# A change to a kernel

A Trainium2 kernel in raw Bass. Each change is traced through the code before it is run; then its result is given, and at the end why.

## The inputs

From the reference program:

~~~python
kernel_name = 'mk_adaln_d1_jaxref_r2_8c51b6'
~~~

The reference program's inputs, by name, type and shape:

~~~text
L0_attn_x: float32 [1, 8192, 512]
L0_attn_A: float32 [512, 16, 16]
L0_attn_Bm: float32 [512, 16]
L0_attn_Cm: float32 [512, 16]
L0_attn_Dm: float32 [512]
L0_attn_ln_w: float32 [512]
L0_attn_ln_b: float32 [512]
L0_attn_W_out: float32 [512, 512]
L0_attn_b_out: float32 [512]
L0_ffn_Win: float32 [512, 64]
L0_ffn_bin_: float32 [64]
L0_ffn_W1: float32 [64, 16]
L0_ffn_b1: float32 [64, 16]
L0_ffn_W2: float32 [64, 16]
L0_ffn_b2: float32 [64]
L0_ffn_Wout: float32 [64, 512]
L0_ffn_bout: float32 [512]
L0_c: float32 [1, 512]
L0_wmod: float32 [512, 3072]
~~~

## The kernel

This version passes the check below. Parts that the changes do not touch are left out, as marked.

~~~python
import numpy as np
import concourse.bass as bass
from concourse import mybir
from contextlib import ExitStack
P = 128
D = 512
T = 8192
NS = 16
L = P
# ... lines 10 to 26 stand in the diff
EPS = 1e-5
TPS = 4
NT = NC // TPS
TPU = 2
NU = NC // TPU
UW = TPU * P
XS = 8
FP = 2
LAG = 4
RELU_RING = 4
# ... lines 37 to 43 stand in the diff
                     Win_in, bin_in, W1_in, b1_in, W2_in, b2_in, Wout_in, bout_in, c_in, wmod_in, out):
    f32 = mybir.dt.float32
    bf16 = mybir.dt.bfloat16
    ALU = mybir.AluOpType
    ACT = mybir.ActivationFunctionType
    AX = mybir.AxisListType
    kscr = nc.dram_tensor("kernel_taps", [D, 2 * L], f32, kind="Internal").ap()
# ... lines 51 to 53 left out
    with ctx:
        def sb(name, shape, dt=f32):
            return ctx.enter_context(nc.sbuf_tensor(name, shape, dt))
        def sem(name):
# ... lines 58 to 69 stand in the diff
        mask8 = sb("mask8", [P, GC])
        par = sb("par", [P, 2])
        ST = sb("ST", [P, 3, NC])
        ccol = sb("ccol", [P, QB])
        DmT = sb("DmT", [P, QB])
        cbsb = sb("cbsb", [P, 2 * QB])
        lnwb = sb("lnwb", [P, 2 * QB])
        bs6 = sb("bs6", [P, 4, 6])
        half_neg = sb("half_neg", [P, 8])
# ... lines 79 to 106 stand in the diff
        part = C0[:, 1024:1280].bitcast(bf16)
        WoutN = C0[:, 1280:1792]
        WoutS = GB
        WinS = sb("WinS", [P, QB, M])
# ... lines 111 to 121 left out
        PS = ctx.enter_context(nc.psum_tensor("PS", [P, 8, 512], f32))
        def pv_ps(r):
            return PS[:, 2 * r:2 * r + 2, :].rearrange("p b (s w) -> p (b s) w", w=128)
        def w_ps(r):
            return PS[:, 4 + r, :].rearrange("p (g w) -> p g w", w=64)
        S = {}
# ... lines 128 to 136 left out
        ld_wm = [sem(f"ld_wm{j}") for j in range(6)]
        x_ld = [sem(f"x_ld{r}") for r in range(XR)]
        t_ld = [sem(f"t_ld{r}") for r in range(3)]
        xc_ld = [sem(f"xc_ld{r}") for r in range(XS)]
# ... lines 141 to 148 stand in the diff
            with nc.allow_non_contiguous_dma(reason="columns of a few hundred elements"):
                sp.dma_start(ccol[:, :], c_in[0].rearrange("(k p) -> p k", p=P)).then_inc(S["ld_c"], 16)
                sp.dma_start(bcn[0:64, :], Bm_in.rearrange("(g c) n -> g (c n)", c=GC)).then_inc(S["ld_bc"], 16)
                sp.dma_start(bcn[64:128, :], Cm_in.rearrange("(g c) n -> g (c n)", c=GC)).then_inc(S["ld_bc"], 16)
                wv = wmod_in.rearrange("(k p) n -> p k n", p=P)
                for i in range(2):
# ... lines 155 to 163 stand in the diff
                sp.dma_start(lnwb[:, QB:], lnb_in.rearrange("(k p) -> p k", p=P)).then_inc(S["ld_small"], 16)
            def load_x(c):
                if c >= XR:
                    sp.wait_ge(S["xh_r"], c - XR + 1)
                sp.dma_start(xst[:, c % XR, :], x_t[:, c, :]).then_inc(x_ld[c % XR], 16)
# ... lines 169 to 175 stand in the diff
                    sp.dma_start(b2row, bout_in.partition_broadcast(P)).then_inc(S["ld_w"], 16)
                    for r in range(2):
                        sp.dma_start(WoutN[64 * r:64 * r + 64, :], Wout_in).then_inc(S["ld_w"], 16)
                        for dst, src in ((W1c, W1_in), (b1c, b1_in), (W2c, W2_in)):
# ... lines 180 to 219 stand in the diff
                sp.wait_ge(S["x3_r"], TPU * (u + 1))
                sp.dma_start(out_t[:, u * TPU:(u + 1) * TPU, :], xr[b]).then_inc(x_st[b], 16)
                if u + XS < NU:
                    sp.wait_ge(x_st[b], 16 * (u // XS + 1))
# ... lines 224 to 227 left out
        def _(gp):
            nch = [0]
            def chain(ins):
                nch[0] += 1
                ins.then_inc(S["pchain"], 1)
                gp.wait_ge(S["pchain"], nch[0])
# ... lines 234 to 244 left out
            def rstd_of(var, mean, rstd, nmr, w, done):
                chain(gp.tensor_scalar(rstd, var, EPS, 0.0, ALU.add, ALU.add))
                chain(gp.tensor_tensor(rstd, rstd, half_neg[:, 0:w], ALU.pow))
                chain(gp.tensor_tensor(nmr, mean, rstd, ALU.mult))
                gp.tensor_scalar(nmr, nmr, -1.0, 0.0, ALU.mult, ALU.add).then_inc(done, 1)
            def scale_x(c):
                gp.wait_ge(S["xh_r"], c + 1)
# ... lines 252 to 289 stand in the diff
                    gp.wait_ge(S["yh_r"], TPS * (v - 1))
                rstd_of(mvy[:, :, 1], mvy[:, :, 0], sy[:, v % 2, 0, :], sy[:, v % 2, 1, :], TPS, S["yr_r"])
            def residual(u):
                gp.wait_ge(xc_ld[u % XS], 16 * (u // XS + 1))
# ... lines 294 to 315 left out
        def _(act):
# ... lines 317 to 320 left out
            act.wait_ge(S["bct_ev"], 1)
            def normalise_x(c):
                act.wait_ge(S["rst_r"], c // LNB + 1)
                if c == 0:
# ... lines 325 to 368 stand in the diff
                act.wait_ge(S["yr_r"], v + 1)
                if u >= 1:
                    act.wait_ge(S["ty_mm"], 2 * u)
                for t in range(TPU):
# ... lines 373 to 424 left out
        def _(dve):
            nch = [0]
            def chain(ins):
                nch[0] += 1
                ins.then_inc(S["dchain"], 1)
                dve.wait_ge(S["dchain"], nch[0])
# ... lines 431 to 436 left out
            def mod_rows(which):
                for i in which:
                    j = MOD_ORDER[i]
                    dve.wait_ge(S["mod_mm"], i + 1)
                    src = PS[:, 6 + i % 2, :]
                    if j == 1:
                        dve.tensor_scalar(CA1, src, 1.0, None, ALU.add).then_inc(S["mod_ev"], 1)
                    elif j == 0:
                        dve.tensor_copy(SA, src).then_inc(S["mod_ev"], 1)
                    elif j in (2, 5):
                        row = GA if j == 2 else GB
                        dve.tensor_scalar(sgn, src, 0.0, 2.0, ALU.is_ge, ALU.mult)
                        chain(dve.tensor_scalar(row, src, -1.0, 0.25, ALU.mult, ALU.max))
                        chain(dve.tensor_tensor(row, row, src, ALU.max))
                        ins = dve.scalar_tensor_tensor(out=row, in0=sgn, scalar=-1.0, in1=row, op0=ALU.add, op1=ALU.mult)
                        ins.then_inc(S["mod_ev"], 1)
                        dve.wait_ge(S["mod_ev"], i + 1)
                    elif j == 4:
                        dve.tensor_scalar(cbsb[:, 0:QB], src[:, 0:QB], 1.0, None, ALU.add).then_inc(S["mod_ev"], 1)
                    else:
                        dve.tensor_copy(cbsb[:, QB:], src[:, 0:QB]).then_inc(S["mod_ev"], 1)
            def stats_x(c):
                dve.wait_ge(x_ld[c % XR], 16 * (c // XR + 1))
                if c >= 4:
                    dve.wait_ge(S["bn_r"], c - 3)
                chain(dve.bn_stats(bs6[:, c % 4, :], xst[:, c % XR, :]))
                dve.bn_aggr(ST[:, 0:2, c], bs6[:, c % 4, :]).then_inc(S["bn_r"], 1)
# ... lines 464 to 528 stand in the diff
            for q in range(QB):
                dve.tensor_scalar(WinS[:, q, :], WinS[:, q, :], cbsb[:, q:q + 1], None, ALU.mult).then_inc(S["dchain"], 1)
            dve.tensor_tensor(b1row, b1row, SA, ALU.add).then_inc(S["dchain"], 1)
            dve.tensor_tensor(b2row, b2row, GB, ALU.mult).then_inc(S["dchain"], 1)
            dve.tensor_tensor(Grow, CA1, GA, ALU.mult).then_inc(S["dchain"], 1)
            nch[0] += 1 + QB + 3
            dve.wait_ge(S["dchain"], nch[0])
# ... lines 536 to 542 stand in the diff
                    chain(dve.tensor_copy(up, part))
                    if i == 0:
                        chain(dve.tensor_scalar(acc, up, ident[:, i:i + 1], None, ALU.mult))
                    else:
# ... lines 547 to 584 left out
            def ffn(p, hs):
                g = gS[:, p % 2, :]
                for h in hs:
# ... lines 588 to 593 left out
                    else:
                        dve.wait_ge(S["ffn_r"], n)
                        ins = dve.scalar_tensor_tensor(out=g, in0=rr[:, h % RELU_RING, :], scalar=W2c[:, h:h + 1],
# ... lines 597 to 623 left out
        def _(pe):
# ... lines 625 to 629 left out
            def mod_row(i):
# ... lines 631 to 633 left out
                if j in (3, 4):
                    for q in range(QB):
                        for k in range(QB):
                            mm = pe.matmul(PS[:, 6 + i % 2, q:q + 1], w[:, k, q * P:(q + 1) * P], ccol[:, k:k + 1],
                                           start=(k == 0), stop=(k == QB - 1))
                else:
                    for k in range(QB):
                        mm = pe.matmul(PS[:, 6 + i % 2, :], crep[:, k, :], w[:, k, :], start=(k == 0), stop=(k == QB - 1))
# ... lines 642 to 749 stand in the diff
            def t_y(u, b):
                pe.wait_ge(S["yh_r"], TPU * (u + 1))
                if u >= 1:
                    pe.wait_ge(S["gelu_r"], QB * (u - 1) + 2 * (b + 1))
                for q in (2 * b, 2 * b + 1):
                    for t in range(TPU):
                        i = (q % 2) * UW + t * P
                        mm = pe.transpose(PS[:, b, i:i + P], hatY[:, t, q * P:(q + 1) * P], ident[:, :])
# ... lines 758 to 768 left out
            def t_x(u, b):
# ... lines 770 to 772 left out
                for q in (2 * b, 2 * b + 1):
                    for t in range(TPU):
                        i = (q % 2) * UW + t * P
                        mm = pe.transpose(PS[:, 4, i:i + P], hatX[:, t, q * P:(q + 1) * P], ident[:, :])
                mm.then_inc(S["tx_mm"], 1)
            def s_prod(u):
# ... lines 779 to 781 left out
                for q in range(QB):
                    for a in range(2):
                        x = x2T[:, q, :].rearrange("p (t a i) -> p a t i", a=2, i=M)[:, a, :, :]
                        mm = pe.matmul(PS[M * a:M * a + M, 5, (u % FP) * P:(u % FP + 1) * P], WinS[:, q, :], x,
# ... lines 786 to 800 left out
            for u in range(NU + LAG):
# ... lines 802 to 813 left out
                    out1(u, 1, (0, 1))
                if 1 <= u <= NU:
                    t_x(u - 1, 1)
                if u < NU:
# ... lines 818 to 829 stand in the diff
def kernel(**inputs):
    import numpy as _np
    import concourse.bacc as _bacc
    from concourse import mybir as _mybir
# ... lines 834 to 844 left out
~~~

## The check

Each version is built for the chip and then run in the instruction-level simulator with its race detector on. The run must end, and the outputs must be finite and agree with the reference within bounds. A version can fail by a data race, a semaphore race, a deadlock, NaN or inf, wrong values, a read of memory that it has not written, or a refusal by the build. The simulator fills memory that was never written with NaN and refuses most reads of bytes that still belong to an earlier tile.

## Change 1, to the kernel above

~~~diff
--- before.py
+++ after.py
@@ -10,17 +10,17 @@
 NC = T // L
 GC = P // NS
 NG = D // GC
-HALVES = 2
-HG = NG // HALVES
-HD = D // HALVES
-OCT = HG // 8
+QRT = 4
+QG = NG // QRT
+OCT = QG // 8
 LEVELS = 7
 PW = L
 H0 = L - NC
 SCANS = 6
 STEPS = LEVELS * OCT
 SSTEPS = SCANS * OCT
-HSTEPS = STEPS + SSTEPS
+LN_STEPS = 2 * STEPS
+UNITS = QG // 4
 QB = D // P
 M = 64
 INNER = 16
@@ -37,7 +37,7 @@
 XR = 10
 LNB = 4
 LNA = 7
-MODE = 5
+MODE = 2
 BDR = 4
 QD = range(0, P, 2 * NS)
 def adaln_ssm_kernel(nc, x_in, A_in, Bm_in, Cm_in, Dm_in, lnw_in, lnb_in, Wo_in, bo_in,
@@ -58,12 +58,11 @@
             return ctx.enter_context(nc.semaphore(name))
         XY = sb("XY", [P, D, NC])
         A0 = sb("arenaA", [P, 8736])
-        PV = A0[:, 0:HG * 144].rearrange("p (g w) -> p g w", w=144)
-        WP = A0[:, 4608:4608 + HG * 129].rearrange("p (g w) -> p g w", w=129)
+        PV = A0[:, 0:2 * QG * 144].rearrange("p (r g w) -> p r g w", r=2, w=144)
+        WP = A0[:, 4608:4608 + 2 * QG * 129].rearrange("p (r g w) -> p r g w", r=2, w=129)
         C0 = sb("arenaC", [P, 8192])
         BDs = C0[:, 0:1024].rearrange("p (r g m) -> p r g m", r=BDR, g=8)
         BDTs = C0[:, 1024:2048].rearrange("p (r g m) -> p r g m", r=BDR, g=8)
-        UR = C0[:, 2048:3072]
         ROWS = sb("ROWS", [P, 4, D])
         ident = sb("ident", [P, P])
         bcs = sb("bcs", [P, 256])
@@ -79,28 +78,27 @@
         CA1, SA, GA, GB = (ROWS[:, i, :] for i in range(4))
         mean_x, rstd_x, nmr_x = (ST[:, i, :] for i in range(3))
         wm_first = XY[:, 0:2 * 4 * 8, :].rearrange("p (j k r) c -> p j k (r c)", j=2, k=4)
-        wm_later = C0[:, 6144:8192].rearrange("p (k n) -> p k n", k=4)
+        wm_later = C0[:, 4608:6656].rearrange("p (k n) -> p k n", k=4)
         crep = GB.rearrange("p (k m) -> p k m", k=4)
-        sgn = C0[:, 6144:6144 + D]
+        sgn = C0[:, 6656:6656 + D]
         bcn = bcs[:, 0:128]
         BCT = bcs[:, 128:256]
-        CM = UR[:, 0:256].rearrange("p (g c) -> p g c", c=GC)
-        ksb = UR[:, 256:512]
-        ktz = UR[:, 512:1024].rearrange("p (b w) -> p b w", b=2)
-        Uring = UR.rearrange("p (r w) -> p r w", r=2)
-        BDH = UR.rearrange("p (r h c) -> p r h c", r=2, h=GC)
-        Tring = C0[:, 3072:6144].rearrange("p (r h i) -> p r h i", r=3, h=GC)
-        xst = C0[:, 3072:3072 + XR * D].rearrange("p (r d) -> p r d", r=XR)
-        zT = A0[:, 0:2048].rearrange("p (r q t) -> p r q t", r=2, q=QB)
-        x2T = A0[:, 2048:3072].rearrange("p (q t) -> p q t", q=QB)
-        hatX = A0[:, 3072:4096].rearrange("p (t d) -> p t d", t=TPU)
-        rr = A0[:, 4096:5120].rearrange("p (r t) -> p r t", r=RELU_RING)
+        CM = C0[:, 2048:2176].rearrange("p (g c) -> p g c", c=GC)
+        ksb = C0[:, 2176:2304]
+        ktz = C0[:, 2304:2560]
+        Uring = C0[:, 2560:3584].rearrange("p (r w) -> p r w", r=2)
+        BDH = C0[:, 3584:4608].rearrange("p (r h c) -> p r h c", r=2, h=GC)
+        Tring = C0[:, 4608:7680].rearrange("p (r h i) -> p r h i", r=3, h=GC)
+        xst = C0[:, 2560:2560 + XR * D].rearrange("p (r d) -> p r d", r=XR)
+        WoT = A0[:, 0:2048].rearrange("p (q d) -> p q d", q=QB)
+        WoN = A0[:, 2048:4096].rearrange("p (o d) -> p o d", o=QB)
+        zT = A0[:, 2048:4096].rearrange("p (r q t) -> p r q t", r=2, q=QB)
+        x2T = A0[:, 4096:5120].rearrange("p (q t) -> p q t", q=QB)
+        hatX = A0[:, 5120:6144].rearrange("p (t d) -> p t d", t=TPU)
+        rr = A0[:, 6144:7168].rearrange("p (r t) -> p r t", r=RELU_RING)
+        hatY = A0[:, 7168:8192].rearrange("p (t d) -> p t d", t=TPU)
         gS = GA.rearrange("p (r t) -> p r t", r=2)
-        hatY = C0[:, 0:1024].rearrange("p (t d) -> p t d", t=TPU)
-        xr = [C0[:, 1024 * i:1024 * (i + 1)].rearrange("p (t d) -> p t d", t=TPU) for i in range(1, 6)]
-        xr += [A0[:, 1024 * i:1024 * (i + 1)].rearrange("p (t d) -> p t d", t=TPU) for i in range(5, 8)]
-        WoN = C0[:, 0:2048].rearrange("p (o d) -> p o d", o=QB)
-        WoT = C0[:, 6144:8192].rearrange("p (q d) -> p q d", q=QB)
+        xr = [C0[:, 1024 * i:1024 * (i + 1)].rearrange("p (t d) -> p t d", t=TPU) for i in range(XS)]
         Grow = CA1
         tmp = SA
         b1row, b2row = C0[:, 0:512], C0[:, 512:1024]
@@ -141,8 +139,28 @@
         x_st = [sem(f"x_st{r}") for r in range(XS)]
         MOD_ORDER = [1, 0, 4, 3, 2, 5]
         H_A, H_B = range(INNER // 2), range(INNER // 2, INNER)
-        def tiles_of(n):
-            return range(NC * n // STEPS, NC * (n + 1) // STEPS)
+        def tiles_of(j):
+            return range(NC * j // LN_STEPS, NC * (j + 1) // LN_STEPS)
+        def stage(q):
+            steps = ([("level", i) for i in range(STEPS)] if q >= 2 else []) + [("taps", 0), ("taps_t", 0)]
+            steps += [("input", i) for i in range(UNITS)] + [("scan", i) for i in range(SSTEPS)]
+            if q == QRT:
+                steps = [(None, 0)]
+            for m, (kind, i) in enumerate(steps):
+                outs = range(QG * m // len(steps), QG * (m + 1) // len(steps)) if q else ()
+                yield kind, q, i, [(q - 1) * QG + g for g in outs]
+        SCHEDULE = [("level", q, i, []) for q in range(2) for i in range(STEPS)]
+        for q in range(QRT + 1):
+            SCHEDULE += list(stage(q))
+        def level_no(q, i):
+            return q * STEPS + i + (2 * SSTEPS + (q - 2) * SSTEPS if q >= 2 else 0)
+        def scan_no(q, i):
+            return (LN_STEPS + q * SSTEPS if q < 2 else level_no(q, STEPS)) + i
+        def step_before(q, k, o):
+            if k == 0:
+                return None
+            return level_no(q, (k - 1) * OCT + o) if k <= LEVELS else scan_no(q, (k - 1 - LEVELS) * OCT + o)
+        ALL_STEPS = scan_no(QRT - 1, SSTEPS)
         block = ctx.enter_context(nc.Block())
         @block.sync
         def _(sp):
@@ -155,9 +173,10 @@
                     j = MOD_ORDER[i]
                     sp.dma_start(wm_first[:, i, :, :], wv[:, :, j * D:(j + 1) * D]).then_inc(ld_wm[j], 16)
             Av = A_in.rearrange("(g c) n m -> (c n) g m", c=GC)
-            def load_A(half):
-                sp.dma_start(PV[:, :, PW:PW + NS], Av[:, half * HG:(half + 1) * HG, :]).then_inc(S["ld_A"], 16)
+            def load_A(q):
+                sp.dma_start(PV[:, q % 2, :, PW:PW + NS], Av[:, q * QG:(q + 1) * QG, :]).then_inc(S["ld_A"], 16)
             load_A(0)
+            load_A(1)
             with nc.allow_non_contiguous_dma(reason="columns of a few hundred elements"):
                 sp.dma_start(DmT[:, :], Dm_in.rearrange("(k p) -> p k", p=P)).then_inc(S["ld_small"], 16)
                 sp.dma_start(lnwb[:, 0:QB], lnw_in.rearrange("(k p) -> p k", p=P)).then_inc(S["ld_small"], 16)
@@ -169,7 +188,7 @@
             for c in range(NC):
                 load_x(c)
             def load_last_weights():
-                sp.wait_ge(S["wo_tr"], QB)
+                sp.wait_ge(S["lvl_mm"], ALL_STEPS)
                 with nc.allow_non_contiguous_dma(reason="columns of a few hundred elements"):
                     sp.dma_start(WinS[:, :, :], Win_in.rearrange("(q p) m -> p q m", p=P)).then_inc(S["ld_w"], 16)
                     sp.dma_start(b1row, bo_in.partition_broadcast(P)).then_inc(S["ld_w"], 16)
@@ -180,40 +199,38 @@
                             sp.dma_start(dst[64 * r:64 * r + 64, :], src).then_inc(S["ld_w"], 16)
                         sp.dma_start(b2c[64 * r:64 * r + 64, :], b2_in.rearrange("(m a) -> m a", a=1)).then_inc(S["ld_w"], 16)
                         sp.dma_start(binc[64 * r:64 * r + 64, :], bin_in.rearrange("(m a) -> m a", a=1)).then_inc(S["ld_w"], 16)
-            for half in range(HALVES):
-                if half:
-                    sp.wait_ge(S["o_mm"], half * HG)
-                    sp.wait_ge(S["bdh_r"], half * HG)
-                    load_A(half)
-                sp.wait_ge(S["kt_r"], half + 1)
-                sp.dma_start(kscr[half * HD:(half + 1) * HD, :].rearrange("(b p) w -> p b w", p=P), ktz).then_inc(S["k_saved"], 16)
-                sp.wait_ge(S["k_saved"], 16 * (half + 1))
-                if half == 0:
-                    sp.wait_ge(S["xy_r"], NC)
-                    for i in range(2, 6):
-                        j = MOD_ORDER[i]
-                        if i > 2:
-                            sp.wait_ge(S["mod_ev"], i)
-                        sp.dma_start(wm_later, wv[:, :, j * D:(j + 1) * D]).then_inc(ld_wm[j], 16)
-                for g in range(HG):
-                    n = half * HG + g
-                    if n >= 3:
-                        sp.wait_ge(S["t_mm"], n - 2)
-                    row = (half * HG + g) * GC
-                    src = bass.AP(kscr.tensor, row * 2 * L, [[1, P], [2 * L, GC], [1, L]])
-                    sp.dma_start(Tring[:, n % 3, :, :], src).then_inc(t_ld[n % 3], 16)
-                    if half == HALVES - 1 and g == 0:
-                        sp.wait_ge(S["lvl_mm"], HALVES * HSTEPS)
-                        sp.dma_start(WoN, Wo_in.rearrange("(o p) d -> p o d", p=P)).then_inc(S["ld_wo"], 16)
-                    if half == HALVES - 1 and g == 2:
-                        load_last_weights()
-            sp.wait_ge(S["t_mm"], NG)
-            sp.wait_ge(S["bdh_r"], NG)
+            sp.wait_ge(S["xh_r"], NC)
+            for i in range(2, 6):
+                j = MOD_ORDER[i]
+                if i > 2:
+                    sp.wait_ge(S["mod_ev"], i)
+                sp.dma_start(wm_later, wv[:, :, j * D:(j + 1) * D]).then_inc(ld_wm[j], 16)
+            sp.wait_ge(S["mod_ev"], 6)
+            for n in range(NG):
+                q, g = n // QG, n % QG
+                if g == 0:
+                    sp.wait_ge(S["k_saved"], 16 * (q + 1))
+                if n >= 3:
+                    sp.wait_ge(S["t_mm"], n - 2)
+                src = bass.AP(kscr.tensor, n * GC * 2 * L, [[1, P], [2 * L, GC], [1, L]])
+                sp.dma_start(Tring[:, n % 3, :, :], src).then_inc(t_ld[n % 3], 16)
+                if g == 2 and 1 <= q < QRT - 1:
+                    sp.wait_ge(S["o_mm"], q * QG)
+                    sp.wait_ge(S["bdh_r"], q * QG)
+                    load_A(q + 1)
+                if g == 3 and q == QRT - 1:
+                    sp.wait_ge(S["o_mm"], q * QG)
+                    sp.wait_ge(S["bdh_r"], q * QG)
+                    sp.dma_start(WoN, Wo_in.rearrange("(o p) d -> p o d", p=P)).then_inc(S["ld_wo"], 16)
+                    load_last_weights()
             def load_unit(u):
                 sp.dma_start(xr[u % XS], x_t[:, u * TPU:(u + 1) * TPU, :]).then_inc(xc_ld[u % XS], 16)
             for u in range(XS):
                 if u == 0:
                     sp.wait_ge(S["prep_r"], 2)
+                if u == 3:
+                    sp.wait_ge(S["t_mm"], NG)
+                    sp.wait_ge(S["bdh_r"], NG)
                 load_unit(u)
             for u in range(NU):
                 b = u % XS
@@ -252,38 +269,40 @@
                 if c == 0:
                     gp.wait_ge(S["mod_ev"], 1)
                 gp.tensor_tensor(XY[:, :, c], XY[:, :, c], CA1, ALU.mult).then_inc(S["xm_r"], 1)
-            for half in range(HALVES):
-                base = half * HSTEPS
-                for n in range(STEPS):
-                    if half == 0:
-                        for c in tiles_of(n):
-                            c1 = 0 if c == 0 else c + 2
-                            if c1 % LNB == 0 and c1 < NC:
-                                gp.wait_ge(S["bn_r"], c1 + LNB)
-                                cc = slice(c1, c1 + LNB)
-                                rstd_of(rstd_x[:, cc], mean_x[:, cc], rstd_x[:, cc], nmr_x[:, cc], LNB, S["rst_r"])
-                            if c >= 1:
-                                scale_x(c - 1)
-                    if n == 1:
-                        if half == 0:
-                            gp.wait_ge(S["bct_ev"], 1)
-                        else:
-                            gp.wait_ge(S["o_mm"], half * HG)
-                        cb = BCT[:, 64 + half * HG:64 + (half + 1) * HG].unsqueeze(2).to_broadcast([P, HG, GC])
-                        gp.tensor_tensor(CM, cb, mask8[:, :].unsqueeze(1).to_broadcast([P, HG, GC]), ALU.mult).then_inc(S["cm_r"], 1)
-                        gp.memset(ktz, 0.0).then_inc(S["kz_r"], 1)
-                if half == 0:
-                    scale_x(NC - 1)
-                gp.wait_ge(S["u_mm"], 8 * (half + 1))
-                gp.memset(BDH[:, :, :, 0:1], 0.0).then_inc(S["bz_r"], 1)
-                for g in range(HG):
-                    n = half * HG + g
-                    if g % 8 == 0:
-                        gp.wait_ge(S["scan_h"], half * SSTEPS + SSTEPS - OCT + g // 8 + 1)
-                    if g >= 2:
-                        gp.wait_ge(S["o_mm"], n - 1)
-                    gp.tensor_tensor(BDH[:, g % 2, :, 1:NC], PV[:, g, H0:H0 + NC - 1].unsqueeze(1).to_broadcast([P, GC, NC - 1]),
-                                     mask8[:, :].unsqueeze(2).to_broadcast([P, GC, NC - 1]), ALU.mult).then_inc(S["bdh_r"], 1)
+            def c_mats(q):
+                if q == 0:
+                    gp.wait_ge(S["bct_ev"], 1)
+                else:
+                    gp.wait_ge(S["k_mm"], q)
+                cb = BCT[:, 64 + q * QG:64 + (q + 1) * QG].unsqueeze(2).to_broadcast([P, QG, GC])
+                gp.tensor_tensor(CM, cb, mask8[:, :].unsqueeze(1).to_broadcast([P, QG, GC]), ALU.mult).then_inc(S["cm_r"], 1)
+            def state_mats(n):
+                q, g = n // QG, n % QG
+                if g % 8 == 0:
+                    gp.wait_ge(S["scan_h"], (q + 1) * SSTEPS - OCT + g // 8 + 1)
+                if n >= 2:
+                    gp.wait_ge(S["o_mm"], n - 1)
+                gp.tensor_tensor(BDH[:, n % 2, :, 1:NC], PV[:, q % 2, g, H0:H0 + NC - 1].unsqueeze(1).to_broadcast([P, GC, NC - 1]),
+                                 mask8[:, :].unsqueeze(2).to_broadcast([P, GC, NC - 1]), ALU.mult).then_inc(S["bdh_r"], 1)
+            gp.memset(ktz[:, L:], 0.0).then_inc(S["kz_r"], 1)
+            c_mats(0)
+            for kind, q, i, outs in SCHEDULE:
+                if kind == "level" and q < 2:
+                    for c in tiles_of(q * STEPS + i):
+                        c1 = 0 if c == 0 else c + 2
+                        if c1 % LNB == 0 and c1 < NC:
+                            gp.wait_ge(S["bn_r"], c1 + LNB)
+                            cc = slice(c1, c1 + LNB)
+                            rstd_of(rstd_x[:, cc], mean_x[:, cc], rstd_x[:, cc], nmr_x[:, cc], LNB, S["rst_r"])
+                        if c >= 1:
+                            scale_x(c - 1)
+                    if q * STEPS + i == LN_STEPS - 1:
+                        scale_x(NC - 1)
+                        gp.memset(BDH[:, :, :, 0:1], 0.0).then_inc(S["bz_r"], 1)
+                if kind == "scan" and i == 0 and q + 1 < QRT:
+                    c_mats(q + 1)
+                for n in outs:
+                    state_mats(n)
             def rstd_y(v):
                 gp.wait_ge(S["yst"], v + 1)
                 if v >= 2:
@@ -325,44 +344,47 @@
                     act.wait_ge(S["mod_mm"], 2)
                 act.activation(XY[:, :, c], xst[:, c % XR, :], ACT.Identity, scale=rstd_x[:, c:c + 1],
                                bias=nmr_x[:, c:c + 1]).then_inc(S["xh_r"], 1)
-            for half in range(HALVES):
-                base = half * HSTEPS
-                if half:
-                    act.wait_ge(S["o_mm"], half * HG)
-                    act.wait_ge(S["bdh_r"], half * HG)
-                act.activation(PV[:, :, PW - 1], BCT[:, half * HG:(half + 1) * HG], ACT.Copy).then_inc(S["v0_r"], 1)
-                act.activation(WP[:, :, L], BCT[:, 64 + half * HG:64 + (half + 1) * HG], ACT.Copy).then_inc(S["v0_r"], 1)
-                for c in tiles_of(0) if half == 0 else ():
-                    normalise_x(c)
-                for n in range(STEPS):
-                    if half == 0 and n + 1 < STEPS:
-                        for c in tiles_of(n + 1):
+            def first_columns(q):
+                if q >= 2:
+                    act.wait_ge(S["o_mm"], (q - 1) * QG)
+                    act.wait_ge(S["bdh_r"], (q - 1) * QG)
+                act.activation(PV[:, q % 2, :, PW - 1], BCT[:, q * QG:(q + 1) * QG], ACT.Copy).then_inc(S["v0_r"], 1)
+                act.activation(WP[:, q % 2, :, L], BCT[:, 64 + q * QG:64 + (q + 1) * QG], ACT.Copy).then_inc(S["v0_r"], 1)
+            for c in tiles_of(0):
+                normalise_x(c)
+            for kind, q, i, outs in SCHEDULE:
+                if kind == "level":
+                    if i == 0:
+                        first_columns(q)
+                    if q < 2:
+                        j = q * STEPS + i + 1
+                        for c in tiles_of(j) if j < LN_STEPS else ():
                             normalise_x(c)
-                    k, o, r, w = n // OCT, n % OCT, (base + n) % 2, 2 ** (n // OCT)
-                    act.wait_ge(S["lvl_mm"], base + n + 1)
-                    act.activation(PV[:, 8 * o:8 * o + 8, PW:PW + NS], pv_ps(r)[:, :, w:w + NS], ACT.Copy)
-                    act.activation(PV[:, 8 * o:8 * o + 8, PW - 2 * w:PW - w], pv_ps(r)[:, :, 0:w], ACT.Copy)
-                    act.activation(WP[:, 8 * o:8 * o + 8, L + 1 - 2 * w:L + 1 - w], w_ps(r)[:, :, 0:w], ACT.Copy).then_inc(S["lvl_ev"], 1)
-                for q in range(8):
-                    n = 8 * half + q
+                    k, o, n = i // OCT, i % OCT, level_no(q, i)
+                    r, w, og = n % 2, 2 ** k, slice(8 * o, 8 * o + 8)
+                    act.wait_ge(S["lvl_mm"], n + 1)
+                    act.activation(PV[:, q % 2, og, PW:PW + NS], pv_ps(r)[:, :, w:w + NS], ACT.Copy)
+                    act.activation(PV[:, q % 2, og, PW - 2 * w:PW - w], pv_ps(r)[:, :, 0:w], ACT.Copy)
+                    act.activation(WP[:, q % 2, og, L + 1 - 2 * w:L + 1 - w], w_ps(r)[:, :, 0:w], ACT.Copy).then_inc(S["lvl_ev"], 1)
+                elif kind == "input":
+                    n = UNITS * q + i
                     act.wait_ge(S["ut_mm"], n + 1)
-                    if q == 0:
-                        act.wait_ge(S["k_saved"], 16 * (half + 1))
-                    if q >= 2:
+                    if n >= 2:
                         act.wait_ge(S["u_mm"], n - 1)
-                    act.activation(Uring[:, q % 2, :], PS[:, 6 + q % 2, :], ACT.Copy).then_inc(S["ut_ev"], 1)
-                for i in range(SSTEPS):
-                    k, o, n = i // OCT, i % OCT, base + STEPS + i
-                    r = n % 2
+                    act.activation(Uring[:, n % 2, :], PS[:, 4 + i % 2, :], ACT.Copy).then_inc(S["ut_ev"], 1)
+                    if i == 0:
+                        act.wait_ge(S["kt_r"], q + 1)
+                        act.dma_start(kscr[q * P:(q + 1) * P, :], ktz).then_inc(S["k_saved"], 16)
+                elif kind == "scan":
+                    k, o, n = i // OCT, i % OCT, scan_no(q, i)
+                    og = slice(8 * o, 8 * o + 8)
                     act.wait_ge(S["lvl_mm"], n + 1)
                     if k == 0:
-                        act.activation(WP[:, 8 * o:8 * o + 8, 0], w_ps(r)[:, :, 0], ACT.Copy)
-                    act.activation(PV[:, 8 * o:8 * o + 8, PW:PW + NS], pv_ps(r)[:, :, NC:NC + NS], ACT.Copy).then_inc(S["lvl_ev"], 1)
-                for g in range(HG):
-                    n = half * HG + g
+                        act.activation(WP[:, q % 2, og, 0], w_ps(n % 2)[:, :, 0], ACT.Copy)
+                    act.activation(PV[:, q % 2, og, PW:PW + NS], pv_ps(n % 2)[:, :, NC:NC + NS], ACT.Copy).then_inc(S["lvl_ev"], 1)
+                for n in outs:
                     act.wait_ge(S["t_mm"], n + 1)
-                    d = n * GC
-                    act.activation(XY[:, d:d + GC, :], PS[:, g % 4, :].rearrange("p (h c) -> p h c", h=GC),
+                    act.activation(XY[:, n * GC:(n + 1) * GC, :], PS[:, 6 + n % 2, :].rearrange("p (h c) -> p h c", h=GC),
                                    ACT.Copy).then_inc(S["y_ev"], 1)
             def yhat(u):
                 v = u * TPU // TPS
@@ -464,65 +486,71 @@
             def shift_x(c):
                 dve.wait_ge(S["xm_r"], c + 1)
                 dve.tensor_tensor(XY[:, :, c], XY[:, :, c], SA, ALU.add).then_inc(S["xy_r"], 1)
-            def power_mats(half, k, o, n):
+            def power_mats(q, k, o, n):
                 if k == 0:
                     if o == 0:
-                        dve.wait_ge(S["ld_A"], 16 * (half + 1))
+                        dve.wait_ge(S["ld_A"], 16 * (q + 1))
                 else:
-                    dve.wait_ge(S["lvl_ev"], n - OCT + 1)
+                    dve.wait_ge(S["lvl_ev"], step_before(q, k, o) + 1)
                 if n >= BDR:
                     dve.wait_ge(S["lvl_mm"], n - BDR + 1)
-                src = PV[:, 8 * o:8 * o + 8, PW:PW + NS].unsqueeze(2).to_broadcast([P, 8, 2, NS])
+                src = PV[:, q % 2, 8 * o:8 * o + 8, PW:PW + NS].unsqueeze(2).to_broadcast([P, 8, 2, NS])
                 msk = par[:, :].unsqueeze(1).unsqueeze(3).to_broadcast([P, 8, 2, NS])
                 dve.tensor_tensor(BDs[:, n % BDR, :, :].rearrange("p g (a m) -> p g a m", m=NS), src, msk,
                                   ALU.mult).then_inc(S["bd_r"], 1)
                 dve.wait_ge(S["bd_r"], n + 1)
                 dve.transpose(BDTs[:, n % BDR, :, :], BDs[:, n % BDR, :, :]).then_inc(S["bdt_r"], 1)
-            for half in range(HALVES):
-                base = half * HSTEPS
-                for n in range(STEPS):
-                    if n == 0 and half == 0:
-                        for c in range(LNA):
-                            stats_x(c)
-                        mod_rows(range(2))
-                    power_mats(half, n // OCT, n % OCT, base + n)
-                    if half == 0:
-                        for c in tiles_of(n):
+            def scan_add(q, i):
+                k, o, n = i // OCT, i % OCT, scan_no(q, i)
+                w = 2 ** k
+                dve.wait_ge(S["lvl_ev"], n + 1)
+                st = PV[:, q % 2, 8 * o:8 * o + 8, H0 + w:H0 + NC]
+                dve.tensor_tensor(st, st, pv_ps(n % 2)[:, :, 0:NC - w], ALU.add).then_inc(S["scan_h"], 1)
+            for c in range(LNA):
+                stats_x(c)
+            mod_rows(range(2))
+            for kind, q, i, outs in SCHEDULE:
+                if kind == "level":
+                    power_mats(q, i // OCT, i % OCT, level_no(q, i))
+                    if q < 2:
+                        for c in tiles_of(q * STEPS + i):
                             if c + LNA < NC:
                                 stats_x(c + LNA)
                             if c >= 2:
                                 shift_x(c - 2)
-                if half == 0:
-                    for c in (NC - 2, NC - 1):
-                        shift_x(c)
-                dve.wait_ge(S["k_mm"], half + 1)
-                dve.tensor_copy(ksb, PS[:, 6, 0:HD]).then_inc(S["k_sb"], 1)
-                dve.wait_ge(S["kt_mm"], half + 1)
-                dve.wait_ge(S["kz_r"], half + 1)
-                if half == 0:
-                    dve.wait_ge(S["ld_small"], 48)
-                chain(dve.tensor_copy(ktz[:, :, 0:L], PS[:, 7, 0:HD].rearrange("p (b w) -> p b w", b=2)))
-                dve.tensor_tensor(ktz[:, :, L - 1], ktz[:, :, L - 1], DmT[:, 2 * half:2 * half + 2], ALU.add).then_inc(S["kt_r"], 1)
-                for q in range(8):
-                    n = 8 * half + q
-                    dve.wait_ge(S["u_mm"], n + 1)
-                    ps = PS[:, q % 4, :].rearrange("p (g a c) -> p g a c", g=4, a=2)
-                    st = PV[:, 4 * q:4 * q + 4, H0:H0 + NC]
+                        if q * STEPS + i == LN_STEPS - 1:
+                            for c in (NC - 2, NC - 1):
+                                shift_x(c)
+                elif kind == "taps":
+                    dve.wait_ge(S["k_mm"], q + 1)
+                    dve.tensor_copy(ksb, PS[:, 0, 0:P]).then_inc(S["k_sb"], 1)
+                elif kind == "taps_t":
+                    dve.wait_ge(S["kt_mm"], q + 1)
+                    if q == 0:
+                        dve.wait_ge(S["ld_small"], 48)
+                    else:
+                        dve.wait_ge(S["k_saved"], 16 * q)
+                    chain(dve.tensor_copy(ktz[:, 0:L], PS[:, 1, 0:P]))
+                    dve.tensor_tensor(ktz[:, L - 1:L], ktz[:, L - 1:L], DmT[:, q:q + 1], ALU.add).then_inc(S["kt_r"], 1)
+                elif kind == "input":
+                    dve.wait_ge(S["u_mm"], UNITS * q + i + 1)
+                    ps = PS[:, i, :].rearrange("p (g a c) -> p g a c", g=4, a=2)
+                    st = PV[:, q % 2, 4 * i:4 * i + 4, H0:H0 + NC]
                     chain(dve.tensor_scalar(st, ps[:, :, 0, :], par[:, 0:1], None, ALU.mult))
                     dve.scalar_tensor_tensor(out=st, in0=ps[:, :, 1, :], scalar=par[:, 1:2], in1=st, op0=ALU.mult,
                                              op1=ALU.add).then_inc(S["u_ev"], 1)
-                dve.wait_ge(S["u_ev"], 8 * (half + 1))
-                for i in range(SSTEPS):
-                    k, o, n = i // OCT, i % OCT, base + STEPS + i
-                    power_mats(half, LEVELS + k, o, n)
+                    dve.wait_ge(S["u_ev"], UNITS * q + i + 1)
+                elif kind == "scan":
+                    power_mats(q, LEVELS + i // OCT, i % OCT, scan_no(q, i))
                     if i >= 1:
-                        scan_add(dve, S, PV, pv_ps, half, base, i - 1, ALU)
-                    if half == 0 and i % MODE == MODE - 1 and i // MODE < 4:
+                        scan_add(q, i - 1)
+                    if i == SSTEPS - 1:
+                        scan_add(q, i)
+                    if q == 0 and i % MODE == MODE - 1 and i // MODE < 4:
                         mod_rows((2 + i // MODE,))
-                scan_add(dve, S, PV, pv_ps, half, base, SSTEPS - 1, ALU)
             for q in range(QB):
                 dve.wait_ge(S["wo_tr"], q + 1)
-                dve.tensor_tensor(WoT[:, q, :], PS[:, 6 + q % 2, :], GA, ALU.mult).then_inc(S["wo_ev"], 1)
+                dve.tensor_tensor(WoT[:, q, :], PS[:, q, :], GA, ALU.mult).then_inc(S["wo_ev"], 1)
             dve.wait_ge(S["ld_w"], 16 * 15)
             dve.wait_ge(S["prep_mm"], 1)
             dve.tensor_tensor(binc, binc, PS[:, 5, 0:1], ALU.add).then_inc(S["dchain"], 1)
@@ -536,7 +564,7 @@
             chain(dve.scalar_tensor_tensor(out=b1c, in0=W1c, scalar=binc, in1=b1c, op0=ALU.mult, op1=ALU.add))
             chain(dve.tensor_tensor(WoutS, WoutN, GB, ALU.mult))
             chain(dve.tensor_tensor(b1row, b1row, GA, ALU.mult))
-            up, acc = PS[:, 7, :], tmp
+            up, acc = PS[:, 4, :], tmp
             for rest, dst in ((b1row, bias1[:, :]), (b2row, bias2)):
                 for i in range(3):
                     chain(dve.tensor_copy(part, rest))
@@ -642,108 +670,121 @@
                 mm.then_inc(S["mod_mm"], 1)
             mod_row(0)
             mod_row(1)
-            for half in range(HALVES):
-                base = half * HSTEPS
-                pe.wait_ge(S["v0_r"], 2 * (half + 1))
-                if half:
-                    pe.wait_ge(S["y_ev"], half * HG)
-                for n in range(STEPS):
-                    k, o, r, w = n // OCT, n % OCT, (base + n) % 2, 2 ** (n // OCT)
-                    b = (base + n) % BDR
-                    pe.wait_ge(S["bdt_r"], base + n + 1)
-                    if base + n >= 2:
-                        pe.wait_ge(S["lvl_ev"], base + n - 1)
-                    for j in range(8):
-                        g = 8 * o + j
+            def level(q, i):
+                k, o, n = i // OCT, i % OCT, level_no(q, i)
+                r, w, b = n % 2, 2 ** k, n % BDR
+                if i == 0:
+                    pe.wait_ge(S["v0_r"], 2 * (q + 1))
+                    if q >= 2:
+                        pe.wait_ge(S["scan_h"], q * SSTEPS)
+                pe.wait_ge(S["bdt_r"], n + 1)
+                if n >= 2:
+                    pe.wait_ge(S["lvl_ev"], n - 1)
+                if k:
+                    pe.wait_ge(S["lvl_ev"], step_before(q, k, o) + 1)
+                for j in range(8):
+                    g = 8 * o + j
+                    for e in QD:
+                        pe.matmul(pv_ps(r)[e:e + 32, j, 0:w + NS], BDTs[e:e + 32, b, j, :], PV[e:e + 32, q % 2, g, PW - w:PW + NS],
+                                  start=True, stop=True)
+                    for e in QD:
+                        mm = pe.matmul(w_ps(r)[e:e + 32, j, 0:w], BDs[e:e + 32, b, j, :], WP[e:e + 32, q % 2, g, L + 1 - w:L + 1],
+                                       start=True, stop=True)
+                mm.then_inc(S["lvl_mm"], 1)
+            def taps(q):
+                pe.wait_ge(S["lvl_ev"], scan_no(q, 0))
+                pe.wait_ge(S["cm_r"], q + 1)
+                if q:
+                    pe.wait_ge(S["scan_h"], q * SSTEPS)
+                for g in range(QG):
+                    mm = pe.matmul(PS[:, 0, g * GC:(g + 1) * GC], PV[:, q % 2, g, 0:L], CM[:, g, :], start=True, stop=True)
+                mm.then_inc(S["k_mm"], 1)
+            def taps_transposed(q):
+                pe.wait_ge(S["k_sb"], q + 1)
+                if q == 0:
+                    pe.wait_ge(S["kz_r"], 1)
+                pe.transpose(PS[:, 1, 0:P], ksb, ident[:, :]).then_inc(S["kt_mm"], 1)
+            def input_mats(q, i):
+                if i >= 2:
+                    pe.wait_ge(S["ut_ev"], UNITS * q + i - 1)
+                for j in range(4):
+                    mm = pe.transpose(PS[:, 4 + i % 2, j * P:(j + 1) * P], PV[:, q % 2, 4 * i + j, 0:L], ident[:, :])
+                mm.then_inc(S["ut_mm"], 1)
+            def inputs(q, i):
+                n = UNITS * q + i
+                if q == 0 and i == 0:
+                    pe.wait_ge(S["xy_r"], NC)
+                pe.wait_ge(S["ut_ev"], n + 1)
+                pe.wait_ge(S["kt_r"], q + 1)
+                for j in range(4):
+                    for e in range(4):
+                        d = (q * QG + 4 * i + j) * GC + 2 * e
+                        mm = pe.matmul(PS[32 * e:32 * e + 32, i, j * P:(j + 1) * P],
+                                       Uring[:, n % 2, j * P + 32 * e:j * P + 32 * e + 32], XY[:, d:d + 2, :], start=True, stop=True)
+                mm.then_inc(S["u_mm"], 1)
+            def scan(q, i):
+                k, o, n = i // OCT, i % OCT, scan_no(q, i)
+                r, b = n % 2, n % BDR
+                if i == 0:
+                    pe.wait_ge(S["u_ev"], UNITS * (q + 1))
+                pe.wait_ge(S["bdt_r"], n + 1)
+                if i >= 2:
+                    pe.wait_ge(S["scan_h"], q * SSTEPS + i - 1)
+                for j in range(8):
+                    g = 8 * o + j
+                    for e in QD:
+                        mm = pe.matmul(pv_ps(r)[e:e + 32, j, 0:NS + NC], BDTs[e:e + 32, b, j, :], PV[e:e + 32, q % 2, g, H0:PW + NS],
+                                       start=True, stop=True)
+                    if k == 0:
                         for e in QD:
-                            pe.matmul(pv_ps(r)[e:e + 32, j, 0:w + NS], BDTs[e:e + 32, b, j, :], PV[e:e + 32, g, PW - w:PW + NS],
-                                      start=True, stop=True)
-                        for e in QD:
-                            mm = pe.matmul(w_ps(r)[e:e + 32, j, 0:w], BDs[e:e + 32, b, j, :], WP[e:e + 32, g, L + 1 - w:L + 1],
+                            mm = pe.matmul(w_ps(r)[e:e + 32, j, 0:1], BDs[e:e + 32, b, j, :], WP[e:e + 32, q % 2, g, L:L + 1],
                                            start=True, stop=True)
-                    mm.then_inc(S["lvl_mm"], 1)
-                pe.wait_ge(S["lvl_ev"], base + STEPS)
-                pe.wait_ge(S["cm_r"], half + 1)
-                for g in range(HG):
-                    mm = pe.matmul(PS[:, 6, g * GC:(g + 1) * GC], PV[:, g, 0:L], CM[:, g, :], start=True, stop=True)
-                mm.then_inc(S["k_mm"], 1)
-                pe.wait_ge(S["k_sb"], half + 1)
-                for b in range(2):
-                    mm = pe.transpose(PS[:, 7, b * P:(b + 1) * P], ksb[:, b * P:(b + 1) * P], ident[:, :])
-                mm.then_inc(S["kt_mm"], 1)
-                pe.wait_ge(S["kt_r"], half + 1)
-                def input_mats(q):
-                    n = 8 * half + q
-                    if q >= 2:
-                        pe.wait_ge(S["ut_ev"], n - 1)
-                    for i in range(4):
-                        mm = pe.transpose(PS[:, 6 + q % 2, i * P:(i + 1) * P], PV[:, 4 * q + i, 0:L], ident[:, :])
-                    mm.then_inc(S["ut_mm"], 1)
-                if half == 0:
-                    pe.wait_ge(S["xy_r"], NC)
-                input_mats(0)
-                for q in range(8):
-                    n = 8 * half + q
-                    if q < 7:
-                        input_mats(q + 1)
-                    pe.wait_ge(S["ut_ev"], n + 1)
-                    if q >= 4:
-                        pe.wait_ge(S["u_ev"], n - 3)
-                    for i in range(4):
-                        for e in range(4):
-                            d = (half * HG + 4 * q + i) * GC + 2 * e
-                            mm = pe.matmul(PS[32 * e:32 * e + 32, q % 4, i * P:(i + 1) * P],
-                                           Uring[:, q % 2, i * P + 32 * e:i * P + 32 * e + 32], XY[:, d:d + 2, :],
-                                           start=True, stop=True)
-                    mm.then_inc(S["u_mm"], 1)
-                pe.wait_ge(S["u_ev"], 8 * (half + 1))
-                for i in range(SSTEPS):
-                    k, o, n = i // OCT, i % OCT, base + STEPS + i
-                    r, b = n % 2, n % BDR
-                    pe.wait_ge(S["bdt_r"], n + 1)
-                    if i >= 2:
-                        pe.wait_ge(S["scan_h"], half * SSTEPS + i - 1)
-                    for j in range(8):
-                        g = 8 * o + j
-                        for e in QD:
-                            mm = pe.matmul(pv_ps(r)[e:e + 32, j, 0:NS + NC], BDTs[e:e + 32, b, j, :], PV[e:e + 32, g, H0:PW + NS],
-                                           start=True, stop=True)
-                        if k == 0:
-                            for e in QD:
-                                mm = pe.matmul(w_ps(r)[e:e + 32, j, 0:1], BDs[e:e + 32, b, j, :], WP[e:e + 32, g, L:L + 1],
-                                               start=True, stop=True)
-                    mm.then_inc(S["lvl_mm"], 1)
-                    if half == 0 and i % MODE == MODE - 1 and i // MODE < 4:
+                mm.then_inc(S["lvl_mm"], 1)
+            def outputs(n):
+                q, g = n // QG, n % QG
+                if n == 0:
+                    pe.wait_ge(S["bz_r"], 1)
+                    pe.wait_ge(S["mod_ev"], 6)
+                if n >= 2:
+                    pe.wait_ge(S["y_ev"], n - 1)
+                pe.wait_ge(S["bdh_r"], n + 1)
+                pe.matmul(PS[:, 6 + n % 2, :], WP[:, q % 2, g, 0:L], BDH[:, n % 2, :, :], start=True, stop=False,
+                          skip_group_check=True).then_inc(S["o_mm"], 1)
+                pe.wait_ge(t_ld[n % 3], 16 * (n // 3 + 1))
+                for h in range(GC):
+                    mm = pe.matmul(PS[:, 6 + n % 2, h * NC:(h + 1) * NC], Tring[:, n % 3, h, :], XY[:, n * GC + h, :],
+                                   start=False, stop=(h == GC - 1), skip_group_check=True)
+                mm.then_inc(S["t_mm"], 1)
+            for kind, q, i, outs in SCHEDULE:
+                if kind == "level":
+                    level(q, i)
+                elif kind == "taps":
+                    taps(q)
+                elif kind == "taps_t":
+                    taps_transposed(q)
+                    input_mats(q, 0)
+                elif kind == "input":
+                    if i + 1 < UNITS:
+                        input_mats(q, i + 1)
+                    inputs(q, i)
+                elif kind == "scan":
+                    scan(q, i)
+                    if q == 0 and i % MODE == MODE - 1 and i // MODE < 4:
                         mod_row(2 + i // MODE)
-                pe.wait_ge(S["scan_h"], (half + 1) * SSTEPS)
-                if half == HALVES - 1:
-                    pe.wait_ge(S["ld_wo"], 16)
-                    for q in range(QB):
-                        if q >= 2:
-                            pe.wait_ge(S["wo_ev"], q - 1)
-                        for o in range(QB):
-                            mm = pe.transpose(PS[:, 6 + q % 2, o * P:(o + 1) * P], WoN[:, o, q * P:(q + 1) * P], ident[:, :])
-                        mm.then_inc(S["wo_tr"], 1)
-                for g in range(HG):
-                    n = half * HG + g
-                    if half == HALVES - 1 and g == HG // 2:
+                for n in outs:
+                    outputs(n)
+                    if n == NG - QG // 2:
+                        pe.wait_ge(S["ld_wo"], 16)
+                        for q1 in range(QB):
+                            for o in range(QB):
+                                mm = pe.transpose(PS[:, q1, o * P:(o + 1) * P], WoN[:, o, q1 * P:(q1 + 1) * P], ident[:, :])
+                            mm.then_inc(S["wo_tr"], 1)
                         pe.wait_ge(S["ld_w"], 16 * 15)
                         for r in range(2):
-                            for q in range(QB):
-                                mm = pe.matmul(PS[64 * r:64 * r + 64, 5, 0:1], WinS[:, q, :], cbsb[:, 4 + q:5 + q], start=(q == 0), stop=(q == QB - 1))
+                            for q1 in range(QB):
+                                mm = pe.matmul(PS[64 * r:64 * r + 64, 5, 0:1], WinS[:, q1, :], cbsb[:, 4 + q1:5 + q1],
+                                               start=(q1 == 0), stop=(q1 == QB - 1))
                         mm.then_inc(S["prep_mm"], 1)
-                    if g >= 4:
-                        pe.wait_ge(S["y_ev"], n - 3)
-                    pe.wait_ge(S["bdh_r"], n + 1)
-                    if g == 0:
-                        pe.wait_ge(S["bz_r"], half + 1)
-                    pe.matmul(PS[:, g % 4, :], WP[:, g, 0:L], BDH[:, g % 2, :, :], start=True, stop=False,
-                              skip_group_check=True).then_inc(S["o_mm"], 1)
-                    pe.wait_ge(t_ld[n % 3], 16 * (n // 3 + 1))
-                    for h in range(GC):
-                        mm = pe.matmul(PS[:, g % 4, h * NC:(h + 1) * NC], Tring[:, n % 3, h, :], XY[:, n * GC + h, :],
-                                       start=False, stop=(h == GC - 1), skip_group_check=True)
-                    mm.then_inc(S["t_mm"], 1)
             pe.wait_ge(S["wo_ev"], QB)
             pe.wait_ge(S["y_ev"], NG)
             pe.wait_ge(S["prep_r"], 2)
@@ -818,12 +859,6 @@
                     out1(u, 1, (2, 3))
                 if u % 2 == 0 and 2 <= u <= NU:
                     s_prod(u - 1)
-def scan_add(dve, S, PV, pv_ps, half, base, i, ALU):
-    k, o, n = i // OCT, i % OCT, base + STEPS + i
-    w = 2 ** k
-    dve.wait_ge(S["lvl_ev"], n + 1)
-    st = PV[:, 8 * o:8 * o + 8, H0 + w:H0 + NC]
-    dve.tensor_tensor(st, st, pv_ps(n % 2)[:, :, 0:NC - w], ALU.add).then_inc(S["scan_h"], 1)
 _INS = ['L0_attn_x', 'L0_attn_A', 'L0_attn_Bm', 'L0_attn_Cm', 'L0_attn_Dm', 'L0_attn_ln_w', 'L0_attn_ln_b',
         'L0_attn_W_out', 'L0_attn_b_out', 'L0_ffn_Win', 'L0_ffn_bin_', 'L0_ffn_W1', 'L0_ffn_b1', 'L0_ffn_W2',
         'L0_ffn_b2', 'L0_ffn_Wout', 'L0_ffn_bout', 'L0_c', 'L0_wmod']
~~~

### Trace

1. The hunks in diff order, with T=8192, NC=64, GC=8, NG=64.
 - Constants: QRT=4, QG=16, OCT=2, STEPS=14, SSTEPS=12, LN_STEPS=28, UNITS=4, MODE=2.
 - Buffers: PV and WP get two quarter slots. ksb, ktz, Uring, BDH, Tring, xst, wm_later, sgn, WoN, WoT, zT, x2T, hatX, rr, hatY and xr move.
 - SCHEDULE, level_no, scan_no and step_before are new.
 - sync: `load_A(0)` and `load_A(1)` are issued together. Mode weights, T loads, WoN and last weights are reordered.
 - gpsimd: c_mats, state_mats, one ktz memset and one BDH memset.
 - scalar: evictions follow SCHEDULE, and the kscr store moves here.
 - vector: power_mats, scan_add, taps (banks 0, 1), inputs (banks 0-3), WoT from banks 0-3, `up` in bank 4.
 - tensor: the same schedule. Input transposes use banks 4/5, outputs use banks 6/7, and WoN transposes use banks 0-3.
 - The old scan_add helper is removed.

2. Sizes. PV takes 2·16·144 = 4608 and WP 2·16·129 = 4128, ending at 8736, the size of A0. In C0: CM 2048:2176, ksb to 2304, ktz to 2560, Uring to 3584, BDH to 4608, Tring to 7680; xst is 2560:7680. All fit in 8192.

3. Step numbers. Levels for q=0,1 are 0..27. Scans are 28..39 and 40..51. `level_no(2,0)` = 28+24 = 52, `scan_no(2,0)` = 66, `level_no(3,0)` = 42+36 = 78, and ALL_STEPS = 92+12 = 104 = 4·26. Numbers rise in SCHEDULE order, so bd_r, bdt_r and lvl_mm count correctly. LN_STEPS equals the old 28, so tile counts are unchanged.

4. `load_A(0)` and `load_A(1)`. Both run `sp.dma_start(PV[:, q % 2, ...]).then_inc(S["ld_A"], 16)` with nothing between them. The first consumer is power_mats(0,0,0,0): `dve.wait_ge(S["ld_A"], 16 * (q + 1))`, a wait for 16, after which it reads `PV[:, q % 2, 8 * o:8 * o + 8, PW:PW + NS]` in slot 0. Can the second load's increments meet that wait? The semaphore can reach 32, and each DMA posts its 16 in single steps from up to 16 independent engines. The Trainium skill's DMA page says two DMAs in flight on one semaphore can pass a wait for the first before its data has landed, and that one issuing queue gives no FIFO completion. Eight increments from each load also make 16.

5. Does anything else order load 0 before that read? DVE first runs stats_x for seven tiles (x_ld) and mod_rows for two (mod_mm). Those semaphores come from other DMAs and from PE. No printed wait on sync separates the two loads. Before the change, `load_A(half)` for half 1 came after o_mm and bdh_r reached 32, so only one load was outstanding at the wait for 16. The suspicion is not closed: this is a wait that different increments can meet.

6. ld_small is waited at its full 48 and ld_w at its full 240. x_ld, t_ld, xc_ld and ld_wm have one semaphore per slot. k_saved: store q+1 follows kt_r q+2, and DVE had waited `16 * (q + 1)` first, so one store is in flight at a time. The third and fourth A loads come after quarters 0 and 1 are consumed, with ld_A 32 already awaited. Only the first pair overlaps.

7. Levels and scans. level n waits lvl_ev n-1; at n=52 it also waits scan_h 24, so bank readers ACT and DVE are finished. scan(q,i) waits scan_h q·12+i-1, meaning add i-2 is done, which is the same octet since OCT=2. DVE makes add i-1 after power_mats(i), which waits on PE and ACT for nothing later than step i-2's eviction, so no cycle forms.

8. Taps and inputs. taps(q) writes bank 0 after lvl_ev reaches scan_no(q,0) and scan_h reaches 12q. The transpose into bank 1 is drained before `inputs`, which waits kt_r. Input transposes in banks 4/5 wait ut_ev from two units back. The memset of `ktz[:, L:]` reaches the store through kz_r, kt_mm and kt_r. CM is rewritten after k_mm q. These close.

9. xst overlays. wm_later waits xh_r 64. The BDH memset follows scale_x(63), which waits xh_r 64. Tring loads wait mod_ev 6, covering wm_later and sgn. Banks 6/7 pass from mode rows to outputs through `pe.wait_ge(S["mod_ev"], 6)`.

10. A refills. Sync at n=18 waits t_mm 16, then o_mm and bdh_r 16. All of quarter 0 is issued in stage 1, before the stage 2 level needs ld_A 48. At n=34 the same holds with 32. No deadlock appears here.

11. WoN. It is `A0[:, 2048:4096]`. PV slot 1 starts at 16·144 = 2304 and ends at 4608. Quarter 3 uses slot 3%2 = 1. At n=51 sync has waited t_mm 49, then waits `S["o_mm"], q * QG` = 48 and bdh_r 48, and starts the WoN DMA. Are the readers of slot 1 finished? state_mats(51) reads `PV[:, 1, 3, H0:H0 + NC - 1]`, which is columns 2304+432+64 = 2800 to 2862, inside WoN. It waits o_mm 50, and sync waits for nothing of the kind.

12. Later groups are worse. state_mats(56) waits scan_h 48 and reads group 8 at 3520 to 3582, also inside WoN. Sync has only bdh_r 48 plus what t_mm 49 implies, so groups up to 11 lie in reach of the load. Octet 1's last scan_add may also be unordered with it. This is a second fault: an unordered DMA write against GpSimd reads, which can also corrupt the states. It needs the run to reach stage 4.

13. WoT at 0:2048 lies in slot 0, free by then. The WoN transposes at n=56 use banks 0-3. state_mats(56) waited scan_h 48, and bdh_r 57 carries that to PE, so those banks are drained. load_unit(3) onward waits t_mm 64 and bdh_r 64. Nothing more is found there.

14. Ranking. Two faults stand. The shared ld_A wait is met at the very first power_mats and holds on any schedule that leaves both loads outstanding. The WoN overlay on PV slot 1 is met only in the last stage and would be a data race. The earlier one should be reported first: the forecast is a semaphore race on ld_A, with the WoN data race as the alternative if the checker accepts the shared semaphore.

Verdict before the run: it fails with a semaphore race (chance of passing: 4 in 100).

### Result

The version failed with a data race.

~~~text
RaceCondition: Single-core race (core 0)
WRITE(arenaA) without proper synchronization with prior op READ(arenaA) which is Pool instruction #196, but this WRITE is only synchronized with Pool instructions through #195. The current op is SDMA packets on HWDGE queue of SP (qSPDynamicHW) engines 0,1,2,3,4,5,6,7,8,9,10,11,12,13,14,15 (#132 on engine 0).
Prior Instruction I-860 :  PL TensorTensor wait:S[o_mm]>=48 out=[dt.float32@arenaC_set+4097:[[8192, 128], [64, 8], [1, 63]]] in=[dt.float32@arenaA_set+2512:[[8736, 128], [0, 8], [1, 63]], dt.float32@mask8_set:[[8, 128], [1, 8], [0, 63]]] op=AluOpType.mult  update:S[bdh_r]++1
Current Instruction I-302 :  SP DMACopy wait:S[bdh_r]>=48 out=[dt.float32@arenaA_set+2048:[[8736, 128], [512, 4], [1, 512]]] in=[dt.float32@in_L0_attn_W_out_set:[[512, 128], [65536, 4], [1, 512]]] queue=qSPDynamicHW mode=Copy oob_is_err=True cce_op=AluOpType.bypass single_packet=False ant_dge_precooked=True  update:S[ld_wo]+=16
~~~

## Trying a fix

Steps 11 and 12 hold: Pool #196 reads arenaA+2512, slot 1 group 1, so it is state_mats(49); I-302 writes WoN from 2048 with bdh_r 48. WoN needs columns dead by then: WP slot 0, 4608:6672, whose last reader is covered by o_mm 48.

~~~diff
--- before.py
+++ after.py
@@ -92,5 +92,5 @@
         xst = C0[:, 2560:2560 + XR * D].rearrange("p (r d) -> p r d", r=XR)
         WoT = A0[:, 0:2048].rearrange("p (q d) -> p q d", q=QB)
-        WoN = A0[:, 2048:4096].rearrange("p (o d) -> p o d", o=QB)
+        WoN = A0[:, 4608:6656].rearrange("p (o d) -> p o d", o=QB)
         zT = A0[:, 2048:4096].rearrange("p (r q t) -> p r q t", r=2, q=QB)
         x2T = A0[:, 4096:5120].rearrange("p (q t) -> p q t", q=QB)
~~~

WoN's 2048 columns fit in WP slot 0's 2064, clear of PV slot 1 and WP slot 1, and the early load stays. WoN now lies under x2T, hatX and rr; the transposes at n = 56 precede the final t_mm, so their likely first writes come later. Left-out lines carry those writes, which is the main risk. The shared ld_A did not stop this run, although the chip hazard of step 4 remains outside this cause. Chance of passing: 84 in 100.

The patched version passed the check.

The run confirms that moving WoN into dead columns removes this race and leaves the rest of the check clean; the patched version was not run on a chip. The patch cures the fault, gives up none of the early load and adds no wait. The forecast guessed at left-out first writes to x2T, hatX and rr. Its "chip hazard of step 4 remains" is false: seven `x_ld` waits already order both A loads before the first `power_mats`.

## Why change 1 failed

The deciding rule, an overwrite ordered after every earlier reader, comes from the message. `t_mm` 49 reaches Pool only through `state_mats(48)`.

Before the change WoN lay in `C0[:, 0:2048]`, over BDs and BDTs, and its load waited for `lvl_mm` to reach `HALVES * HSTEPS`, after their last matmul.

A chip would be exposed too. Quarter 3's states share bytes with the weights, and no semaphore orders the DMA behind the reads, so W_out values can reach BDH. The amount of damage was not run.

The trace in hindsight. Step 14 went wrong by ranking `ld_A` above the overlay, which steps 11 and 12 had right. The patched version still has `load_A(0)` and `load_A(1)` on one semaphore.

Step 5 dismissed x_ld because it comes "from other DMAs". Sync issues the `load_x` DMAs after both A loads, and DVE waits for seven x tiles in `stats_x` before the first `power_mats`. By the Trainium skill's DMA page, a transfer over 128 partitions uses 16 engines, and each engine's increment lands only after every earlier write from that engine. A full x_ld count therefore implies that both A loads have landed. Step 4's mixed count of 16 is possible, but it cannot release the read early. That should have closed the suspicion before the run.

Step 11 tested group 3. The first uncovered reader is group 1, the one in the message.

To carry over. When a buffer is laid over a double-slotted arena, compute each slot's column range and match it with the last quarter that uses that slot before trusting the waits. When two DMAs share a semaphore, check before calling it a race whether something else already orders both ahead of the consumer, such as a wait for the full count of a 16-engine DMA issued after them on the same queue.
